# A change to a kernel

A Trainium2 kernel in raw Bass. Each change is traced through the code before it is run; then its result is given, and at the end why.

## The inputs

From the reference program:

~~~python
kernel_name = 'mk_macaron_d1_jaxref_r8_432e40'
_drawn_inputs = setup_inputs
def setup_inputs(seed: int=0):
    np.random.seed(seed)
    _w = jnp.asarray
    def _L0_attn_setup():
        import jax, jax.numpy as jnp
        import numpy as np
        B, S = (2, 128)
        HIDDEN = 256
        NUM_K, NUM_V = (16, 32)
        DK, DV = (128, 128)
        KCONV = 4
        EPS = 1e-06
        KEY_DIM = NUM_K * DK
        VAL_DIM = NUM_V * DV
        RATIO = NUM_V // NUM_K
        def _l2norm(x):
            return x * jax.lax.rsqrt(jnp.sum(x * x, axis=-1, keepdims=True) + 1e-06)
        key = jax.random.key(seed)
        ks = jax.random.split(key, 8)
        sc = lambda k, shape, s=0.02: jax.random.normal(k, shape, jnp.float32) * s
        return {'hidden_states': jax.random.normal(ks[0], (B, S, HIDDEN), jnp.float32), 'W_qkvz': sc(ks[1], (HIDDEN, 2 * KEY_DIM + 2 * VAL_DIM)), 'W_ba': sc(ks[2], (HIDDEN, 2 * NUM_V)), 'conv_weight': sc(ks[3], (2 * KEY_DIM + VAL_DIM, KCONV), 0.1), 'A_log': jnp.log(jax.random.uniform(ks[4], (NUM_V,), jnp.float32, 0.001, 16.0)), 'dt_bias': jnp.ones((NUM_V,), jnp.float32), 'norm_weight': jnp.ones((DV,), jnp.float32), 'W_out': sc(ks[5], (VAL_DIM, HIDDEN))}
    _L0_attn_in = _L0_attn_setup()
    def _L0_ffn_setup():
        import jax, jax.numpy as jnp
        import numpy as np
        E = 8
        TOP_K = 2
        D = 256
        M = 896
        B, S = (2, 256)
        key = jax.random.key(seed)
        kx, kg, k1, k2, k3 = jax.random.split(key, 5)
        x = jax.random.normal(kx, (B, S, D), dtype=jnp.float32)
        gate_w = jax.random.normal(kg, (D, E), dtype=jnp.float32) / np.sqrt(D)
        w1 = jax.random.normal(k1, (E, D, M), dtype=jnp.float32) / np.sqrt(D)
        w2 = jax.random.normal(k2, (E, M, D), dtype=jnp.float32) / np.sqrt(M)
        w3 = jax.random.normal(k3, (E, D, M), dtype=jnp.float32) / np.sqrt(D)
        return {'x': x, 'gate_w': gate_w, 'w1': w1, 'w2': w2, 'w3': w3}
    _L0_ffn_in = _L0_ffn_setup()
    _d = {'L0_attn_hidden_states': _L0_attn_in['hidden_states'], 'L0_attn_W_qkvz': _L0_attn_in['W_qkvz'], 'L0_attn_W_ba': _L0_attn_in['W_ba'], 'L0_attn_conv_weight': _L0_attn_in['conv_weight'], 'L0_attn_A_log': _L0_attn_in['A_log'], 'L0_attn_dt_bias': _L0_attn_in['dt_bias'], 'L0_attn_norm_weight': _L0_attn_in['norm_weight'], 'L0_attn_W_out': _L0_attn_in['W_out'], 'L0_ffn_gate_w': _L0_ffn_in['gate_w'], 'L0_ffn_w1': _L0_ffn_in['w1'], 'L0_ffn_w2': _L0_ffn_in['w2'], 'L0_ffn_w3': _L0_ffn_in['w3']}
    _x0 = _d['L0_attn_hidden_states']
    _d['L0_attn_hidden_states'] = jax.random.normal(jax.random.fold_in(jax.random.key(seed), 1), (8, 256, 256), dtype=_x0.dtype)
    del _x0
    return _d
def setup_inputs(seed=0):
    import zlib
    import numpy as np
    out = dict(_drawn_inputs(seed))
    spreads = {'L0_attn_dt_bias': (1.0, 0.6), 'L0_attn_norm_weight': (1.0, 0.6)}
    factors = {'L0_attn_W_ba': 8.0, 'L0_attn_A_log': 4.494}
    for name, (base, spread) in spreads.items():
        noise = np.random.default_rng([zlib.crc32(name.encode()), seed]).standard_normal(out[name].shape)
        drawn = base * np.exp(spread * noise) if base else spread * noise
        out[name] = jnp.asarray(drawn.astype(out[name].dtype))
    for name, factor in factors.items():
        out[name] = (out[name] * factor).astype(out[name].dtype)
    return out
~~~

## The kernel

This version passes the check below. Parts that the changes do not touch are left out, as marked.

~~~python
from contextlib import ExitStack
import concourse.bass as bass
from concourse import mybir
F32 = mybir.dt.float32
I32 = mybir.dt.int32
U32 = mybir.dt.uint32
ALU = mybir.AluOpType
ACT = mybir.ActivationFunctionType
AX_X = mybir.AxisListType.X
P = 128
BATCH, SEQ, D = 8, 256, 256
T = BATCH * SEQ
# ... lines 13 to 23 left out
HV = NV // NK
BP = BATCH // 2
UNITS = NK * BP
Q4 = 4
N8 = Q4 * HV
UT = Q4 * P
# ... lines 30 to 39 left out
def at_least(eng, semaphore, value):
    if isinstance(value, int) and value <= 0:
        return
    eng.wait_ge(semaphore, value)
class Pools:
# ... lines 45 to 50 left out
    def ps(self, name, shape):
        return self.ctx.enter_context(self.nc.psum_tensor(self.prefix + name, shape, F32))
# ... lines 53 to 72 left out
def build_constants(nc, c, x_dram, x):
    with nc.Block() as block:
# ... lines 75 to 78 left out
        def _(pool):
# ... lines 80 to 88 left out
            step(g.memset(c["half"][:], 0.5))
# ... lines 90 to 106 left out
def build_norm(nc, c, x, xn, xnT, prefix):
    ctx = ExitStack()
    with ctx:
# ... lines 110 to 113 left out
        turned = [[r.ps(f"turned{g}{k}", [P, 512]) for k in range(KD)] for g in range(2)]
# ... lines 115 to 163 left out
def build_ffn(nc, c, x, xnT, gate_w, w1, w2, w3, rows_in, sums, prefix, first):
    ctx = ExitStack()
    with ctx:
# ... lines 167 to 176 left out
        with routing:
# ... lines 178 to 203 left out
            ps_logits = q.ps("ps_logits", [P, NT, E])
            ps_rank = q.ps("ps_rank", [P, 2, NT, E])
            ps_token = q.ps("ps_token", [P, 2, TILES])
# ... lines 207 to 230 left out
            with nc.Block() as block:
# ... lines 232 to 263 left out
                def _(dve):
# ... lines 265 to 270 left out
                    def over_e(ap):
                        return ap.unsqueeze(2).to_broadcast([P, NT, E])
# ... lines 273 to 289 left out
                    each = c["iota"][:, 0:E].unsqueeze(1).to_broadcast([P, NT, E])
# ... lines 291 to 309 left out
                    first_tile = base[:, 0:E].unsqueeze(1).to_broadcast([P, NT, E])
# ... lines 311 to 321 left out
                    def over(ap, part, width):
                        return ap.rearrange("p t k -> p (t k)")[:, part].unsqueeze(2).to_broadcast([P, part.stop - part.start, width])
                    for k in range(2):
                        part = slice(NT * k, NT * k + NT)
                        every = c["iota"][:, 0:TILES].unsqueeze(1).to_broadcast([P, NT, TILES])
# ... lines 327 to 329 left out
                        for j in range(2):
                            part = slice(NT * k + 8 * j, NT * k + 8 * j + 8)
                            every = columns[:].unsqueeze(1).to_broadcast([P, 8, P])
                            v.tensor_tensor(at_place[:, part, :], every, over(place[:], part, P), ALU.is_equal).then_inc(hots_ready, 1)
                    tile = c["iota"][:, 0:TILES].unsqueeze(2).to_broadcast([P, TILES, E - 1])
                    end = base[:, 1:E].unsqueeze(1).to_broadcast([P, TILES, E - 1])
# ... lines 336 to 362 left out
        with experts:
# ... lines 364 to 369 left out
            ps_up = [[q.ps(f"ps_up{hf}{k}", [P, 512]) for k in range(2)] for hf in range(2)]
            ps_hT = [q.ps(f"ps_hT{k}", [P, 512]) for k in range(2)]
            ps_xT = q.ps("ps_xT", [P, 512])
            ps_y = q.ps("ps_y", [P, 512])
# ... lines 374 to 392 left out
            with nc.Block() as block:
# ... lines 394 to 427 left out
                def _(pe):
                    te = nc.tensor
                    def turn_x(i, b):
                        pe.wait_ge(rows_loaded[b], 16 * (i + 1))
                        at_least(pe, xT_ready, RING * i + b)
                        for k in range(KD):
                            last = te.transpose(ps_xT[:, P * k:P * k + P], xg[b][:, P * k:P * k + P], c["ident"][:])
                        last.then_inc(x_turned, 1)
                    def up(i, b, hf, off):
# ... lines 437 to 440 left out
                        for w in range(2):
                            for k in range(KD):
                                last = te.matmul(ps_up[hf][w][:, 0:MH], xgT[b][:, k, :],
# ... lines 444 to 446 left out
                    def turn_h(i, b):
                        t = RING * i + b
                        pe.wait_ge(h_ready, 2 * t + 2)
                        for j in range(MJ):
                            if j % 4 == 0:
                                at_least(pe, hT_ready[j // 4], t)
                            last = te.transpose(ps_hT[j // 4][:, P * (j % 4):P * (j % 4) + P], h[b][:, P * j:P * j + P],
# ... lines 454 to 456 left out
                    def down(i, b, off):
# ... lines 458 to 461 left out
                        for j in range(MJ):
                            last = te.matmul(ps_y[:, 0:D], hT[b][:, j, :],
# ... lines 464 to 552 left out
def build(nc, x_in, W_qkvz, W_ba, conv_weight, A_log, dt_bias, norm_weight, W_out, gate_w, w1, w2, w3, out,
          parts=("ffn", "attention", "ffn")):
    ctx = ExitStack()
    with ctx:
# ... lines 557 to 560 left out
        c = {name: r.sb(name, shape, dtype) for name, shape, dtype in (
            ("ident", [P, P], F32), ("eps_p", [P, Q4], F32), ("ones", [P, P], F32), ("le", [P, P], F32),
            ("lt", [P, P], F32), ("gt", [P, P], F32), ("minus_half", [P, NT], F32), ("half", [P, NT], F32), ("minus_one", [P, NT], F32),
# ... lines 564 to 582 left out
def attention_front(nc, c, x, xnT, pending, tab, W_ba, A_log, dt_bias, steps_kept, steps_stored, begin_loads):
    ctx = ExitStack()
    with ctx:
# ... lines 586 to 600 left out
        turned = [[q.ps(f"turned{g}{k}", [P, 512]) for k in range(KD)] for g in range(2)]
        ps_ba = [q.ps(f"ps_ba{k}", [P, NT // 2, 4 * NK]) for k in range(2)]
# ... lines 603 to 613 left out
        with nc.Block() as block:
# ... lines 615 to 640 left out
            def _(pe):
                def turn(group):
# ... lines 643 to 649 left out
                def project(group):
# ... lines 651 to 657 left out
                for group in range(4):
                    turn(group)
                    if group:
                        project(group - 1)
                project(3)
# ... lines 663 to 693 left out
            def _(dve):
# ... lines 695 to 715 left out
                def split(k):
                    src = ps_ba[k][:].rearrange("p t (k c v) -> p k t c v", c=2, v=HV)
                    ts = slice(8 * k, 8 * k + 8)
                    for h in range(HV):
                        v.tensor_scalar(b[:, :, ts, h], src[:, :, :, 0, h], -1.0, 80.0, ALU.mult, ALU.min).then_inc(chain, 1)
                        dt = row_all[:, 1, :].rearrange("p (k v) -> p k v", v=HV)[:, :, h]
                        v.tensor_tensor(a[:, :, ts, h], src[:, :, :, 1, h],
                                        dt.unsqueeze(2).to_broadcast([P, NK, 8]), ALU.add).then_inc(chain, 1)
# ... lines 724 to 748 left out
                for h in range(HV):
                    big = row_all[:, 0, :].rearrange("p (k v) -> p k v", v=HV)[:, :, h]
                    link(v.tensor_tensor(a[:, :, :, h], ln4[:, :, :, h], big.unsqueeze(2).to_broadcast([P, NK, NT]),
# ... lines 752 to 758 left out
                link(v.tensor_scalar(tab["minus_start"][:], tab["from_start"][:], -1.0, None, ALU.mult))
STAGE = {
    "load_qk": 12, "proj_qk": 12, "conv_qk": 12, "gate_qk": 12,
    "load_steps": 11, "turn": 11, "ks": 11, "scales": 11, "diag": 11, "products": 11, "scan": 11, "mix": 11,
    "spill": 11,
    "blocks_in": 7,
    "blocks": 6, "low": 6,
    "blocks_out": 2, "load_c": 2, "load_t": 2,
    "load_vz": 1, "proj_v": 1, "conv_v": 1, "gate_v": 1, "z": 1, "z_gate": 1, "turns": 1, "turn_copies": 1,
    "inv_x": 1, "inv_n": 1,
    "load_d": 0, "inv_last": 0,
    "solve": -1, "weigh": -1, "state": -1, "copy_state": -1, "on_state": -1, "from_state": -1, "output": -1,
    "join": -1, "lift": -1,
    "norm": -2, "norm_scale": -2, "shape": -2,
    "y_turn": -3, "y_copy": -3, "project": -3, "add": -3, "load_wo": -3, "out_weights": -3,
}
COUNTS = (3, 2, 2, 2, 2, 2, 1, 0, 2, 1, 1, 0, 2, 1, 1, 0)
STEPS = sum(COUNTS)
UP_READ = sum(COUNTS[:4 * 1 + 3])
FIRST, AFTER = -max(STAGE.values()), -min(STAGE.values())
FILL_SP_ORDER = (("blocks_out",), ("load_wo",), ("load_t",), ("load_vz",), ("load_steps",), ("blocks_in",),
                 ("load_d",), ("load_qk",), ("load_c",), ("spill",))
FILL_PE_ORDER = (("proj_qk", 0), ("proj_qk", 1), ("state",), ("project", 0), ("on_state", 0), ("proj_v", 2),
                 ("project", 1), ("z", 0), ("on_state", 1), ("products", 0), ("y_turn", 0), ("turn", 1), ("inv_n",),
                 ("inv_x", 32), ("solve", 0), ("y_turn", 1), ("proj_v", 3), ("turns", 0), ("inv_last",),
                 ("output", 0), ("turn", 0), ("inv_x", 64), ("solve", 1), ("z", 1), ("products", 1), ("output", 1),
                 ("turns", 1))
FILL_ACT_ORDER = (("conv_v", 2), ("turn_copies", 0), ("turn_copies", 1), ("lift",), ("weigh", 0), ("z_gate", 0),
                  ("z_gate", 1), ("turn", 1), ("turn", 0), ("inv_n",), ("conv_v", 3), ("conv_qk", 0), ("gate_v", 2),
                  ("copy_state",), ("y_copy", 0), ("weigh", 1), ("norm",), ("y_copy", 1), ("conv_qk", 1),
                  ("gate_qk", 0), ("from_state",), ("gate_v", 3), ("inv_last",), ("gate_qk", 1), ("ks",))
FILL_DVE_ORDER = (("conv_v", 2), ("blocks", 0), ("add", 0), ("conv_v", 3), ("join",), ("blocks", 1), ("conv_qk", 0),
                  ("blocks", 2), ("conv_qk", 1), ("scan",), ("inv_x", 32), ("mix", 0), ("shape",), ("mix", 1),
                  ("inv_x", 64), ("blocks", 3), ("from_state",), ("add", 1))
FILL_POOL_ORDER = (("norm_scale",), ("scales",), ("diag",), ("low",), ("out_weights",))
SP_ORDER = (("load_wo",), ("blocks_out",), ("load_c",), ("load_d",), ("load_steps",), ("load_t",), ("blocks_in",),
            ("spill",), ("load_qk",), ("load_vz",))
PE_ORDER = (("inv_x", 32), ("solve", 0), ("proj_qk", 0), ("state",), ("inv_n",), ("proj_qk", 1), ("y_turn", 0),
            ("on_state", 0), ("on_state", 1), ("inv_x", 64), ("turn", 1), ("y_turn", 1), ("project", 0), ("turn", 0),
            ("project", 1), ("proj_v", 2), ("proj_v", 3), ("solve", 1), ("inv_last",), ("products", 0),
            ("products", 1), ("z", 0), ("turns", 0), ("z", 1), ("turns", 1), ("output", 0), ("output", 1))
ACT_ORDER = (("weigh", 0), ("norm",), ("copy_state",), ("conv_qk", 0), ("inv_n",), ("y_copy", 0), ("conv_qk", 1),
             ("from_state",), ("turn", 1), ("y_copy", 1), ("turn", 0), ("inv_last",), ("conv_v", 2), ("conv_v", 3),
             ("weigh", 1), ("ks",), ("gate_v", 2), ("gate_v", 3), ("turn_copies", 0), ("gate_qk", 0),
             ("turn_copies", 1), ("z_gate", 0), ("lift",), ("z_gate", 1), ("gate_qk", 1))
DVE_ORDER = (("inv_x", 32), ("blocks", 0), ("blocks", 1), ("conv_qk", 0), ("conv_qk", 1), ("inv_x", 64), ("add", 0),
             ("from_state",), ("add", 1), ("blocks", 2), ("blocks", 3), ("conv_v", 2), ("conv_v", 3), ("scan",),
             ("mix", 0), ("mix", 1), ("shape",), ("join",))
POOL_ORDER = (("scales",), ("diag",), ("out_weights",), ("norm_scale",), ("low",))
DRAIN_SP_ORDER = (("load_wo",), ("blocks_out",), ("load_c",), ("load_steps",), ("load_qk",), ("load_t",),
                  ("load_d",), ("blocks_in",), ("load_vz",), ("spill",))
DRAIN_PE_ORDER = (("solve", 0), ("inv_last",), ("inv_x", 32), ("state",), ("on_state", 0), ("on_state", 1),
                  ("y_turn", 0), ("solve", 1), ("y_turn", 1), ("proj_qk", 0), ("project", 0), ("turn", 1),
                  ("turn", 0), ("proj_qk", 1), ("project", 1), ("proj_v", 2), ("proj_v", 3), ("products", 0),
                  ("inv_n",), ("z", 0), ("inv_x", 64), ("products", 1), ("turns", 0), ("turns", 1), ("z", 1),
                  ("output", 0), ("output", 1))
DRAIN_ACT_ORDER = (("weigh", 0), ("copy_state",), ("from_state",), ("y_copy", 0), ("y_copy", 1), ("norm",),
                   ("turn", 1), ("turn", 0), ("conv_v", 2), ("conv_v", 3), ("conv_qk", 0), ("gate_v", 2), ("inv_n",),
                   ("weigh", 1), ("ks",), ("gate_v", 3), ("conv_qk", 1), ("turn_copies", 0), ("gate_qk", 0),
                   ("gate_qk", 1), ("z_gate", 0), ("z_gate", 1), ("inv_last",), ("turn_copies", 1), ("lift",))
DRAIN_DVE_ORDER = (("from_state",), ("inv_x", 32), ("blocks", 0), ("add", 0), ("conv_qk", 0), ("blocks", 1),
                   ("add", 1), ("conv_v", 2), ("conv_v", 3), ("scan",), ("inv_x", 64), ("mix", 0), ("mix", 1),
# ... lines 821 to 823 left out
def build_attention(nc, c, x, xnT, pending, W_qkvz, W_ba, conv_weight, A_log, dt_bias, norm_weight, W_out):
    ctx = ExitStack()
    with ctx:
# ... lines 827 to 829 left out
        tab.update({n: r.sb("t_" + n, [P, UNITS * Q4]) for n in ("vscale", "q_eps")})
# ... lines 831 to 859 left out
        qk = [r.sb(f"qk{k}", [P, 2, UT]) for k in range(2)]
        vT = r.sb("vT", [P, HV, UT])
        squares = r.sb("squares", [P, Q4, P])
# ... lines 863 to 868 left out
        ks_made = r.sb("ks_made", [P, Q4, P])
        mt = [r.sb(f"mt{k}", [P, N8, P]) for k in range(2)]
        pt = [r.sb(f"pt{k}", [P, N8, P]) for k in range(2)]
        ks = [r.sb(f"ks{k}", [P, Q4, P]) for k in range(2)]
        late_qk = [r.sb(f"late_qk{k}", [P, 2, 2, P]) for k in range(2)]
        vr = [r.sb(f"vr{k}", [P, N8, P]) for k in range(2)]
        zs = [r.sb(f"zs{k}", [P, N8, P]) for k in range(4)]
        inv = [r.sb(f"inv{k}", [P, N8, 64]) for k in range(2)]
        invT = [r.sb(f"invT{k}", [P, N8, P]) for k in range(3)]
        xb32 = r.sb("xb32", [P, N8, 32])
        xb64 = r.sb("xb64", [P, N8, 64])
        wv = r.sb("wv", [P, N8, P])
        state = r.sb("state", [P, Q4, P])
        o_state = r.sb("o_state", [P, Q4, P])
        y = [r.sb(f"y{k}", [P, N8, P]) for k in range(2)]
        yT = r.sb("yT", [P, N8, P])
        osum = [r.sb(f"osum{k}", [P, N8]) for k in range(2)]
        up = r.sb("up", [P, BLK, BLK])
        w_ups = [r.sb(f"w_up{k}", [P, BLK, BLK]) for k in range(2)]
        w_low = r.sb("w_low", [P, BLK, BLK])
# ... lines 889 to 896 stand in the diff
        pt_kept = dram("pt_kept", (UNITS * P, N8 * P))
        ks_kept = dram("ks_kept", (UNITS * P, Q4 * P))
        qk_kept = dram("qk_kept", (UNITS * P, 4, P))
        blocks_kept = dram("blocks_kept", (NK * 2 * P, BLK * BLK))
# ... lines 901 to 907 stand in the diff
                 "u_psum", "w_ready", "s_psum", "s_ready", "ks0_psum", "qs0_psum", "rhs_ready", "o_state_ready",
                 "o_psum", "joined", "lifted", "squared", "shape_step", "shape_ready", "y_ready", "y_turned", "yT_ready",
                 "out_psum", "added", "pool_passed")
        s = {n: r.sem(n) for n in names}
        s.update({n: r.dma_sem(n) for n in ("steps_loaded", "blocks_loaded",
                                            "blocks_stored")})
        s.update({n: [r.dma_sem(f"{n}{k}") for k in range(2)] for n in ("spilled", "c_loaded", "d_loaded")})
        s["t_loaded"] = [r.dma_sem(f"t_loaded{k}") for k in range(3)]
        SPILL, CL, TL, DL = 16 * 4, 16 * 4, 16 * 4, 16 * 3
        def two(u):
            return u[1] % 2
        def idx(u):
            return BP * u[0] + u[1]
        def of_two(u):
            return 2 * u[0] + u[1] // 2 + 1
        def shift(u, by):
            t = u[1] + by
            return u[0] + t // BP, t % BP
        def seen(u, at, of):
            return min(max(idx(u) - STAGE[at[0]] + STAGE[of[0]] + (BEFORE[of] < BEFORE[at]), 0), UNITS)
        def channels(u, ct):
            return qk[two(u)][:, ct, :] if ct < 2 else vT[:, ct - 2, :]
        def per_unit(name, u):
            return tab[name][:, bass.ds(N8 * idx(u), N8)]
        def per_chunk(name, u):
            return tab[name][:, bass.ds(Q4 * idx(u), Q4)]
# ... lines 934 to 946 left out
        with nc.Block() as block:
            @block.sync
            def _(sp):
# ... lines 950 to 955 left out
                def load_steps(u):
                    at_least(sp, s["decay_ready"], idx(u))
# ... lines 958 to 960 left out
                    sp.dma_start(steps_e[:], row.to_broadcast([P, N8 * P])).then_inc(s["steps_loaded"], 16)
# ... lines 962 to 972 left out
                def spill(u):
                    done = s["spilled"][two(u)]
                    sp.wait_ge(s["qk_ready"], 2 * idx(u) + 2)
                    late = qk[two(u)][:].rearrange("p a (b c m) -> p (a b) c m", b=2, c=2)[:, :, 1, :]
# ... lines 977 to 979 left out
                    sp.wait_ge(s["pt_ready"], idx(u) + 1)
                    sp.dma_start(unit_rows(pt_kept, u), pt_made[:].rearrange("p n m -> p (n m)")).then_inc(done, 16)
                    sp.wait_ge(s["mt_ready"], idx(u) + 1)
# ... lines 983 to 1009 left out
                        q, o = slice(BLK * a, BLK * a + BLK), BLK * (a % 2)
                        sp.dma_start(inv[two(u)][q, :, o:o + BLK], block_rows(u, 1, a)).then_inc(done, 16)
                def load_t(u):
                    sp.wait_ge(s["blocks_stored"], 32 * (u[0] + 1))
                    at_least(sp, s["u_psum"], 2 * (idx(u) - 2))
                    for a in range(P // BLK):
                        q = slice(BLK * a, BLK * a + BLK)
                        sp.dma_start(invT[idx(u) % 3][q, :, q], block_rows(u, 0, a)).then_inc(s["t_loaded"][idx(u) % 3], 16)
                def load_d(u):
                    done = s["d_loaded"][two(u)]
                    sp.wait_ge(s["spilled"][two(u)], SPILL * of_two(u))
                    at_least(sp, s["o_psum"], 2 * (idx(u) - 1))
                    sp.dma_start(pt[two(u)][:].rearrange("p n m -> p (n m)"), unit_rows(pt_kept, u)).then_inc(done, 16)
                    sp.dma_start(ks[two(u)][:].rearrange("p n m -> p (n m)"), unit_rows(ks_kept, u)).then_inc(done, 16)
                    sp.dma_start(late_qk[two(u)][:].rearrange("p a b m -> p (a b) m"), unit_rows(qk_kept, u)).then_inc(done, 16)
                walk((FILL_SP_ORDER, SP_ORDER, DRAIN_SP_ORDER), {"load_qk": load_qk, "load_vz": load_vz, "load_wo": load_wo, "spill": spill,
                          "blocks_in": blocks_in, "blocks_out": blocks_out, "load_c": load_c, "load_t": load_t,
                          "load_d": load_d, "load_steps": load_steps})
            @block.tensor
            def _(pe):
                te = nc.tensor
# ... lines 1031 to 1037 stand in the diff
                    at_least(pe, s["v_ready"], 2 * seen(u, me, ("turns", 0)) - 1)
# ... lines 1039 to 1045 stand in the diff
                    at_least(pe, s["ss_done"], 2 * seen(u, me, ("turn", 0)))
                    at_least(pe, s["v_ready"], 2 * seen(u, me, ("turns", 1)))
                    at_least(pe, s["o_state_ready"], seen(u, me, ("on_state", 1)))
                    at_least(pe, s["yT_ready"], 2 * seen(u, me, ("y_turn", 1)))
                def proj_qk(u, ct):
                    if ct == 0:
                        pe.wait_ge(qk_loaded[u[0] % 2], QKL * (u[0] // 2 + 1))
                    me = ("proj_qk", ct)
                    at_least(pe, s["qk_free"], 2 * idx(u) - 1 + ct)
                    at_least(pe, s["z_free"], 2 * seen(u, me, ("z", ct)) - 1 + ct)
                    at_least(pe, s["added"], 2 * seen(u, me, ("project", ct)) - 1 + ct)
                    for k in range(KD):
                        last = te.matmul(proj_bank[ct][:], w_qk[u[0] % 2][:, k, ct * P:(ct + 1) * P],
                                         xnT[:, k, UT * u[1]:UT * u[1] + UT], start=(k == 0), stop=(k == KD - 1))
                    last.then_inc(s["qk_projected"], 1)
                def proj_v(u, ct):
                    v = ct - 2
                    if v == 0:
                        pe.wait_ge(vz_loaded, VZL * (u[0] + 1))
                    me = ("proj_v", ct)
                    at_least(pe, s["qk_free"], 2 * seen(u, me, ("proj_qk", v)) - 1 + v)
                    at_least(pe, s["z_free"], 2 * seen(u, me, ("z", v)) - 1 + v)
                    at_least(pe, s["added"], 2 * seen(u, me, ("project", v)) - 1 + v)
                    for k in range(KD):
                        last = te.matmul(proj_bank[v][:], w_vz[:, k, v * P:(v + 1) * P],
                                         xnT[:, k, UT * u[1]:UT * u[1] + UT], start=(k == 0), stop=(k == KD - 1))
                    last.then_inc(s["v_projected"], 1)
                def z(u, half):
                    me = ("z", half)
                    pe.wait_ge(s["v_free"], 2 * idx(u) + 1 + half)
                    at_least(pe, s["qk_free"], 2 * seen(u, me, ("proj_qk", half)) - 1 + half)
                    at_least(pe, s["added"], 2 * seen(u, me, ("project", half)) - 1 + half)
                    for t in range(2):
                        for k in range(KD):
                            last = te.matmul(proj_bank[half][:, 256 * t:256 * t + 256],
                                             xnT[:, k, bass.ds(UT * u[1] + P * (2 * half + t), P)],
                                             w_vz[:, k, 2 * P:4 * P], start=(k == 0), stop=(k == KD - 1))
                    last.then_inc(s["z_projected"], 1)
                def turn(u, a):
                    pe.wait_ge(s["qk_ready"], 2 * idx(u) + 2)
                    (bank1_read if a else bank3_read)(u, ("turn", a))
                    for t in range(Q4):
# ... lines 1088 to 1102 stand in the diff
                    for t in (2 * half, 2 * half + 1):
                        for v in range(HV):
                            n = HV * t + v
                            last = te.transpose(gen[1 + 2 * half][:, P * (n % 4):P * (n % 4) + P],
                                                vT[:, v, P * t:P * t + P], c["ident"][:])
                    last.then_inc(s["v_turned"], 1)
                def last_of(u, n):
                    return te.matmul(inv_bank[1][0:64, 64 * n:64 * n + 64], xb64[64:P, n, :], invT[idx(u) % 3][64:P, n, 64:P],
                                     start=True, stop=True)
                def inv_x(u, b):
                    m, w = mt[two(u)], inv[two(u)]
                    if b == 32:
                        pe.wait_ge(s["c_loaded"][two(u)], CL * of_two(u))
                        at_least(pe, s["x_ready"], 2 * idx(u))
                        for n in range(N8):
                            te.matmul(inv_bank[0][32:64, 32 * n:32 * n + 32], m[0:32, n, 32:64], w[0:32, n, 0:32], start=True, stop=True)
                            last = te.matmul(inv_bank[0][96:P, 32 * n:32 * n + 32], m[64:96, n, 96:P], w[64:96, n, 0:32],
                                             start=True, stop=True, tile_position=(64, 96))
                        last.then_inc(s["x_psum"], 1)
                        return
# ... lines 1123 to 1125 left out
                    for n in range(N8):
# ... lines 1127 to 1130 left out
                        x64 = te.matmul(inv_bank[0][64:P, 64 * n:64 * n + 64], m[0:64, n, 64:P], w[0:64, n, :], start=True, stop=True)
                    x64.then_inc(s["x_psum"], 1)
                def inv_n(u):
# ... lines 1134 to 1137 left out
                    for n in range(N8):
                        at = slice(32 * n, 32 * n + 32)
                        te.matmul(inv_bank[1][32:64, at], w[32:64, n, 32:64], xb32[32:64, n, :], start=True, stop=True)
                        te.matmul(inv_bank[1][0:32, at], xb32[32:64, n, :], w[32:64, n, 32:64], start=True, stop=True)
                        last = te.matmul(inv_bank[1][64:96, at], xb32[96:P, n, :], w[96:P, n, 96:P], start=True, stop=True,
# ... lines 1143 to 1153 left out
                def solve(u, ch):
# ... lines 1155 to 1159 left out
                    bank0_read(u, ("solve", ch))
                    for b in range(2):
                        for v in range(HV):
                            n, m = 4 * b + 2 * ch + v, 2 * b + v
                            last = te.matmul(gen[0][:, P * m:P * m + P], invT[idx(u) % 3][:, n, :], vr[two(u)][:, n, :],
                                             start=True, stop=True)
                    last.then_inc(s["u_psum"], 1)
                def state_(u):
# ... lines 1168 to 1170 left out
                    for b in range(2):
                        for v in range(HV):
                            last = te.matmul(gen[1][:, P * (2 * b + v):P * (2 * b + v) + P], ks[two(u)][:, 2 * b + v, :],
                                             wv[:, 4 * b + v, :], start=True, stop=True)
                    last.then_inc(s["s_psum"], 1)
                def on_state(u, of):
                    pe.wait_ge(s["s_ready"], idx(u) + 1)
                    (bank3_read if of else bank2_read)(u, ("on_state", of))
                    for b in range(2):
                        last = te.matmul(gen[2 + of][:, 256 * b:256 * b + 256], late_qk[two(u)][:, 1 - of, b, :],
                                         state[:, 2 * b:2 * b + 2, :].rearrange("p n m -> p (n m)"), start=True, stop=True)
                    last.then_inc(s["qs0_psum" if of else "ks0_psum"], 1)
                def output(u, ch):
                    pe.wait_ge(s["d_loaded"][two(u)], DL * of_two(u))
                    pe.wait_ge(s["w_ready"], 2 * idx(u) + 1 + ch)
                    (bank2_read if ch else bank1_read)(u, ("output", ch))
                    for b in range(2):
                        for v in range(HV):
                            n, m = 4 * b + 2 * ch + v, 2 * b + v
                            last = te.matmul(gen[1 + ch][:, P * m:P * m + P], pt[two(u)][:, n, :], wv[:, n, :],
                                             start=True, stop=True)
                    last.then_inc(s["o_psum"], 1)
                def y_turn(u, half):
                    pe.wait_ge(s["y_ready"], idx(u) + 1)
                    (bank3_read if half else bank1_read)(u, ("y_turn", half))
                    for m in range(4):
                        last = te.transpose(gen[1 + 2 * half][:, P * m:P * m + P], y[two(u)][:, 4 * half + m, :], c["ident"][:])
                    last.then_inc(s["y_turned"], 1)
                def project(u, half):
                    me = ("project", half)
                    pe.wait_ge(s["yT_ready"], 2 * idx(u) + half + 1)
                    if half == 0:
                        pe.wait_ge(s["w_out_ready"], u[0] + 1)
                    at_least(pe, s["qk_free"], 2 * seen(u, me, ("proj_qk", half)) - 1 + half)
                    at_least(pe, s["v_free"], 2 * seen(u, me, ("proj_v", 2 + half)) - 1 + half)
                    at_least(pe, s["z_free"], 2 * seen(u, me, ("z", half)) - 1 + half)
                    at_least(pe, s["added"], 2 * idx(u) - 1 + half)
                    for t in range(2):
                        for v in range(HV):
                            last = te.matmul(proj_bank[half][:, 256 * t:256 * t + 256], yT[:, 2 * (2 * half + t) + v, :],
                                             w_out[u[0] % 2][:, v, :], start=(v == 0), stop=(v == HV - 1))
                    last.then_inc(s["out_psum"], 1)
                walk((FILL_PE_ORDER, PE_ORDER, DRAIN_PE_ORDER), {"proj_qk": proj_qk, "proj_v": proj_v, "z": z, "turn": turn,
                          "products": products, "turns": turns,
                          "inv_x": inv_x, "inv_n": inv_n, "inv_last": inv_last,
                          "solve": solve, "state": state_, "on_state": on_state, "output": output, "y_turn": y_turn,
                          "project": project})
            @block.scalar
            def _(act):
# ... lines 1220 to 1226 stand in the diff
                    v = ct - 2
                    act.wait_ge(s["v_projected"], 2 * idx(u) + v + 1)
                    at_least(act, s["v_turned"], 2 * idx(u))
                    sc.activation(channels(u, ct), proj_bank[v][:], ACT.Copy, scale=taps_v[:, v, 3:4]).then_inc(s["acc_v"], 1)
                def gate_qk(u, ct):
                    act.wait_ge(s["qk_free"], 2 * idx(u) + ct + 1)
                    sc.activation(channels(u, ct), channels(u, ct), ACT.Silu).then_inc(s["qk_ready"], 1)
                def gate_v(u, ct):
                    v = ct - 2
                    act.wait_ge(s["v_free"], 2 * idx(u) + v + 1)
                    sc.activation(channels(u, ct), channels(u, ct), ACT.Silu).then_inc(s["v_gated"], 1)
                def z_gate(u, half):
                    act.wait_ge(s["z_projected"], 2 * idx(u) + 1 + half)
                    at_least(act, s["y_ready"], idx(u) - 3)
                    sc.activation(zs[u[1]][:, 4 * half:4 * half + 4, :].rearrange("p n m -> p (n m)"), proj_bank[half][:],
                                  ACT.Silu).then_inc(s["z_free"], 1)
                def turn(u, a):
                    act.wait_ge(s["qk_turned"], 2 * idx(u) + 2 - a)
                    at_least(act, s["ss_done"], 2 * idx(u) + 1 - a)
                    at_least(act, s["b_ready"], idx(u) - 1)
                    src = gen[1 if a else 3]
                    for t in range(Q4):
# ... lines 1249 to 1251 left out
                def ks_(u):
                    act.wait_ge(s["qk_turned"], 2 * idx(u) + 1)
                    act.wait_ge(s["kscale_ready"], idx(u) + 1)
                    at_least(act, s["spilled"][1 - two(u)], SPILL * of_two(shift(u, -1)))
                    for b in range(2):
                        for v in range(HV):
                            last = sc.activation(ks_made[:, 2 * b + v, :], gen[1][:, 2 * P * b:2 * P * b + P], ACT.Copy,
                                                 scale=small[two(u)][:, 24 + 4 * b + v:25 + 4 * b + v])
                    last.then_inc(s["k_ready"], 1)
                def turn_copies(u, half):
                    act.wait_ge(s["v_turned"], 2 * idx(u) + half + 1)
                    act.wait_ge(s["vscale_ready"], idx(u) + 1)
                    at_least(act, s["u_psum"], 2 * (idx(u) - 1))
                    for t in (2 * half, 2 * half + 1):
                        last = sc.activation(vr[two(u)][:, 2 * t:2 * t + 2, :].rearrange("p n m -> p (n m)"),
                                             gen[1 + 2 * (t // 2)][:, 256 * (t % 2):256 * (t % 2) + 256],
                                             ACT.Copy, scale=tab["vscale"][:, bass.ds(Q4 * idx(u) + t, 1)])
                    last.then_inc(s["v_ready"], 1)
                def inv_n(u):
                    act.wait_ge(s["n_psum"], idx(u) + 1)
                    sc.copy(inv[two(u)][32:64, :, 0:32], inv_bank[1][32:64, 0:256].rearrange("p (n m) -> p n m", m=32)).then_inc(s["n_copied"], 1)
                    for q in (slice(0, 32), slice(64, 96)):
                        last = sc.copy(invT[idx(u) % 3][q, :, q.start + 32:q.start + 64],
                                       inv_bank[1][q, 0:256].rearrange("p (n m) -> p n m", m=32))
                    last.then_inc(s["n_copied_t"], 1)
                def inv_last(u):
                    act.wait_ge(s["last_psum"], idx(u) + 1)
                    sc.copy(invT[idx(u) % 3][0:64, :, 64:P], inv_bank[1][0:64, :].rearrange("p (n m) -> p n m", m=64)).then_inc(s["invT_ready"], 1)
                def weigh(u, ch):
                    act.wait_ge(s["u_psum"], 2 * idx(u) + ch + 1)
                    sc.copy(chunk(wv[:], ch), gen[0][:].rearrange("p (b v m) -> p b v m", b=2, v=HV)).then_inc(s["w_ready"], 1)
                def copy_state(u):
                    act.wait_ge(s["s_psum"], idx(u) + 1)
                    sc.copy(state[:].rearrange("p n m -> p (n m)"), gen[1][:]).then_inc(s["s_ready"], 1)
                def from_state(u):
                    act.wait_ge(s["qs0_psum"], idx(u) + 1)
                    at_least(act, s["joined"], idx(u))
                    for b in range(2):
                        for v in range(HV):
                            m = 2 * b + v
                            last = sc.activation(o_state[:, m, :], gen[3][:, P * m:P * m + P], ACT.Copy,
                                                 scale=tab["from_start"][:, bass.ds(N8 * idx(u) + 4 * b + 2 + v, 1)])
                    last.then_inc(s["o_state_ready"], 1)
                def lift(u):
                    act.wait_ge(s["o_psum"], 2 * idx(u) + 1)
                    at_least(act, s["y_turned"], 2 * (idx(u) - 1))
                    sc.copy(chunk(y[two(u)][:], 0), gen[1][:].rearrange("p (b v m) -> p b v m", b=2, v=HV)).then_inc(s["lifted"], 1)
# ... lines 1299 to 1306 left out
                def y_copy(u, half):
                    act.wait_ge(s["y_turned"], 2 * idx(u) + half + 1)
                    at_least(act, s["out_psum"], 2 * (idx(u) - 1) + half + 1)
                    sc.copy(yT[:, 4 * half:4 * half + 4, :].rearrange("p n m -> p (n m)"), gen[1 + 2 * half][:]).then_inc(s["yT_ready"], 1)
                walk((FILL_ACT_ORDER, ACT_ORDER, DRAIN_ACT_ORDER), {"conv_qk": conv_qk, "conv_v": conv_v, "gate_qk": gate_qk, "gate_v": gate_v,
                           "z_gate": z_gate, "turn": turn, "ks": ks_,
                           "turn_copies": turn_copies, "inv_n": inv_n,
# ... lines 1314 to 1316 left out
            def _(dve):
# ... lines 1318 to 1322 left out
                        ins = v_.scalar_tensor_tensor(out=dst[:, :, back:], in0=src[:, :, 0:SEQ - back],
                                                      scalar=taps[:, 3 - back:4 - back], in1=dst[:, :, back:],
                                                      op0=ALU.mult, op1=ALU.add)
                        if back < KCONV - 1:
                            ins.then_inc(s[step], 1)
                            dve.wait_ge(s[step], before + back)
                    return ins
                def conv_qk(u, ct):
                    dve.wait_ge(s["acc_qk"], 2 * idx(u) + ct + 1)
                    filter_rows(channels(u, ct), proj_bank[ct][:], taps_qk[u[0] % 2][:, ct, :], "step_qk",
                                4 * idx(u) + 2 * ct).then_inc(s["qk_free"], 1)
                def conv_v(u, ct):
                    v = ct - 2
                    dve.wait_ge(s["acc_v"], 2 * idx(u) + v + 1)
                    filter_rows(channels(u, ct), proj_bank[v][:], taps_v[:, v, :], "step_v",
                                4 * idx(u) + 2 * v).then_inc(s["v_free"], 1)
                def scan(u):
                    dve.wait_ge(s["steps_loaded"], 16 * (idx(u) + 1))
                    dve.wait_ge(s["diag_ready"], idx(u) + 1)
                    v_.tensor_tensor_scan(decay[:].rearrange("p n m -> p (n m)"), steps_e[:],
# ... lines 1343 to 1351 stand in the diff
                def blocks(u, piece):
                    kh, part = u
                    w_up = w_ups[kh % 2]
                    n = [STEPS * kh + sum(COUNTS[:4 * part + piece])]
                    if not COUNTS[4 * part + piece]:
                        return
                    at_least(dve, s["block_step"], n[0])
                    def mark(ins):
                        n[0] = n[0] + 1
                        ins.then_inc(s["block_step"], 1)
                    def link(ins):
                        mark(ins)
                        dve.wait_ge(s["block_step"], n[0])
                    def triple(at, rows, cols, deep):
                        return terms[:, at:at + rows * cols * deep].rearrange("p (j i k) -> p j i k", i=cols, k=deep)
                    def left(m, j, k, rows, cols, deep):
                        return m[:, j:j + rows, k:k + deep].unsqueeze(2).to_broadcast([P, rows, cols, deep])
                    def turned(m, i, k, rows, cols, deep):
                        return m[:, i:i + cols, k:k + deep].unsqueeze(1).to_broadcast([P, rows, cols, deep])
                    def right(m, k, i, rows, cols, deep):
                        return m[:, k:k + deep, i:i + cols].rearrange("p k i -> p i k").unsqueeze(1).to_broadcast([P, rows, cols, deep])
# ... lines 1373 to 1382 left out
                    def level_cols(b, pairs):
                        size = b * b
                        for p in pairs:
                            o = 2 * b * p
                            r_ = half_way[:, (p - pairs[0]) * size:(p - pairs[0] + 1) * size].rearrange("p (j k) -> p j k", k=b)
                            last = v_.tensor_tensor(triple((p - pairs[0]) * size * b, b, b, b),
                                                    r_.unsqueeze(2).to_broadcast([P, b, b, b]),
# ... lines 1390 to 1402 left out
                    def wide_cols(i, cols, deep):
                        r_ = half_way[:].rearrange("p (j k) -> p j k", k=16)[:, :, 0:deep]
                        return v_.tensor_tensor(triple(0, 16, cols, deep), r_.unsqueeze(2).to_broadcast([P, 16, cols, deep]),
# ... lines 1406 to 1445 left out
                def inv_x(u, b):
# ... lines 1447 to 1450 left out
                    v_.tensor_scalar(to[q], inv_bank[0][q, 0:N8 * b].rearrange("p (n m) -> p n m", m=b), -1.0, None,
                                     ALU.mult).then_inc(s["x_ready"], 1)
                def from_state(u):
                    dve.wait_ge(s["ks0_psum"], idx(u) + 1)
                    for b in range(2):
                        for v in range(HV):
                            n, m = 4 * b + 2 + v, 2 * b + v
                            last = v_.scalar_tensor_tensor(out=vr[two(u)][:, n, :], in0=gen[2][:, P * m:P * m + P],
# ... lines 1459 to 1461 left out
                def join(u):
# ... lines 1463 to 1465 left out
                    v_.tensor_tensor(chunk(y[two(u)][:], 1), gen[2][:].rearrange("p (b v m) -> p b v m", b=2, v=HV),
# ... lines 1467 to 1473 left out
                def add(u, half):
                    dve.wait_ge(s["out_psum"], 2 * idx(u) + half + 1)
                    t = Q4 * u[1] + 2 * half
                    dst = x[:, t:t + 2, :].rearrange("p t d -> p (t d)")
                    v_.tensor_tensor(dst, dst, proj_bank[half][:], ALU.add).then_inc(s["added"], 1)
                v_.memset(inv_bank[0][:], 0.0)
                walk((FILL_DVE_ORDER, DVE_ORDER, DRAIN_DVE_ORDER), {"conv_qk": conv_qk, "conv_v": conv_v, "mix": mix, "blocks": blocks,
                           "inv_x": inv_x, "scan": scan,
# ... lines 1482 to 1484 left out
            def _(pool):
# ... lines 1486 to 1508 left out
                def diag(u):
                    pool.wait_ge(s["b_ready"], idx(u) + 1)
                    at_least(pool, s["mt_ready"], idx(u))
                    at_least(pool, s["pt_ready"], idx(u))
                    apart()
                    g.affine_select(out=decay[:], in_=per_unit("b", u).unsqueeze(2).to_broadcast([P, N8, P]),
                                    compare_op=ALU.is_equal, fill=0.0, base=0, pattern=[[0, N8], [-1, P]],
                                    channel_multiplier=1).then_inc(s["diag_ready"], 1)
# ... lines 1517 to 1524 left out
                def scales(u):
# ... lines 1526 to 1535 left out
                    g.tensor_tensor(per_chunk("vscale", u), sm[:, 8:12], c["half"][:, 0:4], ALU.pow).then_inc(s["vscale_ready"], 1)
# ... lines 1537 to 1539 left out
                    g.tensor_tensor(per_unit("b", u).rearrange("p (t v) -> p t v", v=HV),
                                    per_unit("beta", u).rearrange("p (t v) -> p t v", v=HV),
                                    sm[:, 16:20].unsqueeze(2).to_broadcast([P, Q4, HV]), ALU.mult).then_inc(s["b_ready"], 1)
# ... lines 1543 to 1545 left out
                    g.tensor_tensor(sm[:, 24:32], per_unit("b", u), per_unit("to_end", u), ALU.mult).then_inc(s["kscale_ready"], 1)
                def norm_scale(u):
                    n = [2 * idx(u)]
                    ev = per_chunk("q_eps", u).unsqueeze(2).to_broadcast([P, Q4, HV])
# ... lines 1550 to 1583 left out
~~~

## The check

Each version is built for the chip and then run in the instruction-level simulator with its race detector on. The run must end, and the outputs must be finite and agree with the reference within bounds. A version can fail by a data race, a semaphore race, a deadlock, NaN or inf, wrong values, a read of memory that it has not written, or a refusal by the build. The simulator fills memory that was never written with NaN and refuses most reads of bytes that still belong to an earlier tile. The race detector takes semaphore waits and drains, with what follows from them, as order. Queue order serves between TensorE's matmuls and transposes, except in the row-tile case below; on another engine it does not order a compute instruction's write after an earlier compute instruction's read, whatever the distance. It also counts as data races, when nothing orders them, two engines on one PSUM bank and 32-partition quadrant, reads included; two matmuls from different row tiles of one tiling mode into one bank and quadrant; and two Pool instructions in which different Q7 cores both read or both write the same 16 partitions, the cores being counted from each operand's start partition. A wait on an engine's compute instruction covers its earlier compute instructions. Most reads of SBUF or PSUM bytes last written under another tensor's name are refused, padding included.

## Change 1, to the kernel above

~~~diff
--- before.py
+++ after.py
@@ -889,8 +889,10 @@
         terms = r.sb("terms", [P, 2048])
         half_way = r.sb("half_way", [P, 256])
         up_turned = r.sb("up_turned", [P, 16, 16])
-        bank = [r.ps(f"bank{k}", [P, 512]) for k in range(8)]
-        proj_bank, inv_bank, gen = bank[0:2], bank[2:4], bank[4:8]
+        bank = [r.ps(f"bank{k}", [P, 512]) for k in range(6)]
+        pair = r.ps("pair", [P, 2 * 512])
+        proj_bank, inv_bank = bank[0:2], bank[2:4]
+        gen = [pair[:, 0:512], bank[4], pair[:, 512:1024], bank[5]]
         def dram(name, shape):
             return nc.dram_tensor(name, shape, F32, kind="Internal").ap()
         mt_kept = dram("mt_kept", (NK * P, BP * N8, P))
@@ -901,7 +903,7 @@
         names = ("w_out_ready", "nw_ready", "qk_projected", "v_projected", "z_projected", "qk_free", "v_free", "z_free",
                  "acc_qk", "acc_v", "step_qk", "step_v", "qk_ready", "v_gated",
                  "ss_done", "scales_step", "vscale_ready", "b_ready",
-                 "kscale_ready", "diag_ready", "decay_ready", "kk_done", "kq_done", "mt_ready",
+                 "kscale_ready", "diag_ready", "decay_ready", "kk_kq_done", "mt_ready",
                  "pt_ready", "v_turned", "qk_turned", "v_ready", "k_ready", "block_step", "low_ready",
                  "inv_zeroed", "w_up_ready",
                  "x_psum", "x_ready", "n_psum", "n_copied", "n_copied_t", "last_psum", "invT_ready",
@@ -1031,7 +1033,8 @@
                 def bank0_read(u, me):
                     at_least(pe, s["w_ready"], 2 * seen(u, me, ("solve", 0)) - 1)
                     at_least(pe, s["w_ready"], 2 * seen(u, me, ("solve", 1)))
-                    at_least(pe, s["pt_ready"], seen(u, me, ("products", 1)))
+                    at_least(pe, s["mt_ready"], seen(u, me, ("products", 0)))
+                    at_least(pe, s["pt_ready"], seen(u, me, ("products", 0)))
                 def bank1_read(u, me):
                     at_least(pe, s["s_ready"], seen(u, me, ("state",)))
                     at_least(pe, s["k_ready"], seen(u, me, ("turn", 1)))
@@ -1039,7 +1042,8 @@
                     at_least(pe, s["lifted"], seen(u, me, ("output", 0)))
                     at_least(pe, s["yT_ready"], 2 * seen(u, me, ("y_turn", 0)) - 1)
                 def bank2_read(u, me):
-                    at_least(pe, s["mt_ready"], seen(u, me, ("products", 0)))
+                    at_least(pe, s["mt_ready"], seen(u, me, ("products", 1)))
+                    at_least(pe, s["pt_ready"], seen(u, me, ("products", 1)))
                     at_least(pe, s["rhs_ready"], seen(u, me, ("on_state", 0)))
                     at_least(pe, s["joined"], seen(u, me, ("output", 1)))
                 def bank3_read(u, me):
@@ -1088,15 +1092,14 @@
                         tt = slice(P * t, P * t + P)
                         last = te.transpose(gen[1 if a else 3][:, tt], qk[two(u)][:, a, tt], c["ident"][:])
                     last.then_inc(s["qk_turned"], 1)
-                def products(u, of):
-                    me = ("products", of)
+                def products(u, half):
+                    me = ("products", half)
                     pe.wait_ge(s["qk_ready"], 2 * idx(u) + 2)
-                    (bank0_read if of else bank2_read)(u, me)
-                    q, k = qk[two(u)][:, 0, :], qk[two(u)][:, 1, :]
-                    for t in range(Q4):
+                    (bank2_read if half else bank0_read)(u, me)
+                    for t in (2 * half, 2 * half + 1):
                         tt = slice(P * t, P * t + P)
-                        last = te.matmul(gen[0 if of else 2][:, tt], k[:, tt], q[:, tt] if of else k[:, tt], start=True, stop=True)
-                    last.then_inc(s["kq_done" if of else "kk_done"], 1)
+                        last = te.matmul(pair[:, 256 * t:256 * t + 256], qk[two(u)][:, 1, tt], qk[two(u)][:, :, tt], start=True, stop=True)
+                    last.then_inc(s["kk_kq_done"], 1)
                 def turns(u, half):
                     pe.wait_ge(s["v_gated"], 2 * idx(u) + 2)
                     (bank3_read if half else bank1_read)(u, ("turns", half))
@@ -1220,7 +1223,7 @@
                 sc = nc.scalar
                 def conv_qk(u, ct):
                     act.wait_ge(s["qk_projected"], 2 * idx(u) + ct + 1)
-                    at_least(act, s["kq_done"], idx(u) - 1)
+                    at_least(act, s["kk_kq_done"], 2 * (idx(u) - 1))
                     at_least(act, s["spilled"][two(u)], SPILL * (of_two(u) - 1))
                     sc.activation(channels(u, ct), proj_bank[ct][:], ACT.Copy, scale=taps_qk[u[0] % 2][:, ct, 3:4]).then_inc(s["acc_qk"], 1)
                 def conv_v(u, ct):
@@ -1343,9 +1346,10 @@
                                           decay[:].rearrange("p n m -> p (n m)"), 0.0, ALU.mult, ALU.add).then_inc(s["decay_ready"], 1)
                 def mix(u, of):
                     dve.wait_ge(s["decay_ready"], idx(u) + 1)
-                    dve.wait_ge(s["kq_done" if of else "kk_done"], idx(u) + 1)
+                    dve.wait_ge(s["kk_kq_done"], 2 * idx(u) + 2)
                     at_least(dve, s["spilled"][1 - two(u)], SPILL * of_two(shift(u, -1)))
-                    both = gen[0 if of else 2][:].rearrange("p (t m) -> p t m", m=P).unsqueeze(2).to_broadcast([P, Q4, HV, P])
+                    kq_kk = pair[:].rearrange("p (t a m) -> p t a m", a=2, m=P)
+                    both = kq_kk[:, :, 0 if of else 1, :].unsqueeze(2).to_broadcast([P, Q4, HV, P])
                     v_.tensor_tensor((pt_made if of else mt_made)[:].rearrange("p (t v) m -> p t v m", v=HV), both,
                                      decay[:].rearrange("p (t v) m -> p t v m", v=HV),
                                      ALU.mult).then_inc(s["pt_ready" if of else "mt_ready"], 1)
~~~

### Trace

1. Hunks in order.
   - Allocation: `bank` shrinks to 6, and `pair` is [P, 1024] F32 (two banks). `gen[0]` and `gen[2]` become the halves of `pair`; `gen[1]` and `gen[3]` become `bank[4]` and `bank[5]`.
   - Names: `kk_done` and `kq_done` become `kk_kq_done`.
   - `bank0_read`: waits on `mt_ready` and `pt_ready` for `("products", 0)`.
   - `bank2_read`: the same pair for `("products", 1)`.
   - `products(u, half)`: half 0 writes tiles 0,1 in `gen[0]`, half 1 writes tiles 2,3 in `gen[2]`, each matmul with N=256.
   - ACT `conv_qk`: waits `kk_kq_done` at `2 * (idx(u) - 1)`.
   - DVE `mix`: waits `2 * idx(u) + 2` and reads both banks of `pair`.

2. Space and addresses. 6 + 2 = 8 banks of 2 KiB, the whole 16 KiB. Six one-bank tensors come first, so `pair` starts at a bank boundary. Each matmul output is 256 fp32 = 1 KiB: t=0 at bytes 0, t=1 at 1024, t=2 at 2048, t=3 at 3072. None crosses a bank, so the Trainium skill's (PSUM page) limit of one bank per matmul holds.

3. Values. The stationary operand is `qk[two(u)][:, 1, tt]` (k), and the moving one is `qk[two(u)][:, :, tt]`, q then k, 2 x 128 columns. Columns 256t..+128 hold k.T q, and the next 128 hold k.T k. `mix` views `(t a m)` and takes `0 if of else 1`: `pt_made` gets kq and `mt_made` gets kk, as before. The DVE operand has steps 256, 0, 1 with one PSUM input, which is legal. Each matmul has `start=True` and nothing accumulates across them, so clearing bits of the bank loses no data.

4. Is the moving operand's free shape (2,128) against an output of 256 refused? The element counts agree, and the instruction takes a multi-dimensional pattern. No printed line shows a refusal.

5. Semaphore counts. Unit u gives `kk_kq_done` 2·idx+1 and 2·idx+2, both from TensorE in order. `mix` waits 2·idx+2, which covers both halves. For `conv_qk` at unit 2, the wait is 2, so unit 0's products are done before `qk[0]` is rewritten. Unit 63 waits 124, i.e. unit 61. Right.

6. Bank conflicts. Writers of `gen[0]` are solve 0, solve 1 and products 0; readers are ACT `weigh` and DVE `mix`. `bank0_read` covers both mixes and both weighs. Writers of `gen[2]` are on_state 0, output 1 and products 1; its readers are all on DVE. `bank2_read` covers them. Can `weigh` read `gen[0]` beside a `mix`? Solve waits for the earlier mixes, and products 0 waits for the earlier weighs, so no.

7. The order of PE work now matters, because `seen` adds `BEFORE[of] < BEFORE[at]`. The definitions of `BEFORE` and `walk` are left out. The natural reading is positions in `PE_ORDER`, with step s running unit s + STAGE. In `PE_ORDER`: solve 0, solve 1, inv_last, products 0, products 1, output 1. So products 0 at step s waits for `w_ready` ≥ 2·(idx − 11 − 1 + 1) = 2s, the `weigh` 1 of the same step. Formerly, of the two products steps, only products 1 had that wait.

8. Steady step, s=20. ACT before `weigh` 1: weigh 0, norm, copy_state, conv_qk, inv_n, y_copy, from_state, turn, inv_last, conv_v. The PE partners of these (solve 0, state, proj_qk, inv_n, y_turn, on_state 1, turn, inv_x 64, proj_v) all stand before products 0. DVE `from_state` stands before `mix`, so `rhs_ready` for products 1 comes. `joined` is needed only from the previous step. No cycle.

9. Fill. `FILL_PE_ORDER` has products 0 before solve 0. Does products 0 wait for a later solve? Only if a fill step has s ≥ 1. The same list has inv_n before inv_x 32, both stage 1 on one unit, and inv_n reads the `xb32` that inv_x 32 leads to. The starting kernel passes, so fill must end before s = -1. There `seen` of solve is 0 and no wait is made. In fill, `mix` 0 now needs products 1, behind turn 1 and turn 0; these wait on earlier units' reads by ACT, not on this mix. Closed.

10. Drain. `DRAIN_PE_ORDER` runs: solve 0, inv_last, inv_x 32, ..., solve 1, ..., proj_v 3, products 0, inv_n, z 0, inv_x 64, products 1. `DRAIN_ACT_ORDER` runs: ..., gate_v 2, inv_n, weigh 1, ks. Is a drain step possible in which products is active? Products is active while s + 11 ≤ 63, so s ≤ 52.

11. Trace s = 52 under the drain lists. PE reaches products 0 for unit 63. `bank0_read` asks for `w_ready` ≥ 2·52 = 104. Unit 51's `weigh` 1 gives the 104th increment. ACT must pass `inv_n` for unit 53 first: `act.wait_ge(s["n_psum"], idx(u) + 1)`, 54. That increment comes from PE `inv_n` for unit 53, which stands after products 0. PE waits for ACT, ACT for PE: a cycle. Before the change products 0 called `bank2_read`, which has no `w_ready`, and the wait sat on products 1, after inv_n.

12. Does the drain begin at s = 52? `walk` is left out. The printed orders bound it. In the DVE drain list `add` 0 precedes `conv_qk` 0, while PE `project` 0 waits for `qk_free` of the same step's proj_qk 0. With stage 12 active that would hang, so drain starts no earlier than s = 52, the first step in which stage 12 has run out. That is also the natural boundary.

13. Evidence for exactly 52: the stage 11 entries in the drain lists agree across engines. ACT ks precedes turn_copies 0, which fits PE turns 0 waiting for `k_ready`; turn 1 and turn 0 follow y_copy; from_state precedes mix. The stage 12 entries do not agree. Lists made for steps where stage 11 still runs look like this. A drain from s = 53 on would have no products and no cycle.

14. Weighing. Arithmetic, layout, counts and bank guards close in the steady part. The one fault is the moved `w_ready` wait on products 0 in the drain order, a PE/ACT cycle met at s = 52 on every schedule if the drain list serves that step. The unseen `walk` leaves doubt. The forecast is a deadlock. Were it a pass, the riskiest access would be `mix` reading both banks, closed by the two reads in `bank0_read` and `bank2_read`.

Verdict before the run: it deadlocks (chance of passing: 32 in 100).

### Result

The version deadlocked.

~~~text
DeadlockException: Deadlock detected!
simulate(): machine quiescent with 9 timeline(s) still parked — deadlock:
  Core 0: PE waits for ACT, ACT waits for PE.
  The program has branches, so an instruction said to be still to come may never run.
  Core 0: PE is stuck at I-19089 (EventSemaphore, just before kernel.py:1101): at_w_ready (Sem214) is 103 and must be >= 104. ACT I-27067 (TensorCopy, kernel.py:1285) would add 1, but comes 3 instructions after I-27063, where ACT is stuck; 24 more instructions would add to it.
  Core 0: ACT is stuck at I-27063 (TensorCopy, kernel.py:1275): at_n_psum (Sem208) is 53 and must be >= 54. PE I-19118 (Matmult, kernel.py:1145) would add 1, but comes 27 instructions after I-19089, where PE is stuck; 10 more instructions would add to it.
  Core 0: DVE is stuck at I-32548 (EventSemaphore, just before kernel.py:1455): at_x_psum (Sem206) is 107 and must be >= 108. PE I-19144 (Matmult, kernel.py:1134) would add 1, but comes 49 instructions after I-19089, where PE is stuck; 20 more instructions would add to it.
  Core 0: SP is stuck at I-5323 (DMACopy, kernel.py:981): at_k_ready (Sem201) is 63 and must be >= 64. ACT I-27074 (Activation, kernel.py:1261) would add 1, but comes 8 instructions after I-27063, where ACT is stuck.
  Core 0: PL is stuck at I-35203 (EventSemaphore, 
~~~

## Trying a fix

Step 11 found it. PE stands at products 0 with `w_ready` 103 of 104; ACT stands at `inv_n` with `n_psum` 53 of 54, ahead of the `weigh` 1 that gives 104. The repair must issue PE `inv_n` before products 0 in `DRAIN_PE_ORDER`; the bank guard has to stay.

~~~diff
--- before.py
+++ after.py
@@ -810,6 +810,6 @@
 DRAIN_PE_ORDER = (("solve", 0), ("inv_last",), ("inv_x", 32), ("state",), ("on_state", 0), ("on_state", 1),
                   ("y_turn", 0), ("solve", 1), ("y_turn", 1), ("proj_qk", 0), ("project", 0), ("turn", 1),
-                  ("turn", 0), ("proj_qk", 1), ("project", 1), ("proj_v", 2), ("proj_v", 3), ("products", 0),
-                  ("inv_n",), ("z", 0), ("inv_x", 64), ("products", 1), ("turns", 0), ("turns", 1), ("z", 1),
+                  ("turn", 0), ("proj_qk", 1), ("project", 1), ("proj_v", 2), ("proj_v", 3), ("inv_n",),
+                  ("products", 0), ("z", 0), ("inv_x", 64), ("products", 1), ("turns", 0), ("turns", 1), ("z", 1),
                   ("output", 0), ("output", 1))
 DRAIN_ACT_ORDER = (("weigh", 0), ("copy_state",), ("from_state",), ("y_copy", 0), ("y_copy", 1), ("norm",),
~~~

With `inv_n` first, ACT gets `n_psum` 54, passes `inv_n` and runs `weigh` 1, whose `u_psum` comes from the earlier solve 1. Products 0 then passes, and DVE gets its `x_psum` before `mix`. The users of `gen[0]` and `gen[2]` keep their relative order, so the `seen` counts stay valid. No space or count changes. The risk is a left-out wait in PE `inv_n`, or a race that the deadlock hid; both look unlikely. Chance of passing: 91 in 100.

The patched version passed the check.

The pass confirms that issuing `inv_n` ahead of products 0 removes the cycle, and no race or wrong value showed behind it; the patched version was not run on a chip. This is a cure: every guard and the whole change stay. It gives up products 0 running before `inv_n` in the drain. The try's "must" was too strong: by the printed lists the cycle could also be mended in `DRAIN_ACT_ORDER`, by putting `weigh` 1 ahead of `inv_n`; that was not run.

## Why change 1 failed

The deciding rule comes from the code and the message: each engine's waits hold back its later instructions, so a guard must be satisfiable without any work queued behind it on the same engine. In the starting kernel products 0 called `bank2_read`, which has no `w_ready`; of the two products steps only products 1, behind `inv_n` in the drain, called `bank0_read`. A chip would hang too: the Trainium skill's page on debugging hangs lists unsatisfiable semaphore waits as a cause.

The trace in hindsight. Steps 10 and 11 decided it, and both hold. Steps 7, 9, 12 and 13 rested on the left-out `walk` and `BEFORE`; the two counts that step 11 worked out are those in the message, which bears out its reading of `seen` and that step 52 is walked with the drain lists. The doubt in step 4 about the (2,128) moving operand is settled by the pass of the patched version. That pass also bears out the values, counts and bank guards of steps 3, 5 and 6, and the check found no second fault behind the first.

To carry over. When a producer is moved to another PSUM bank, its guard brings along that bank's other readers. Trace each newly acquired wait through every issue order, drain included, and check that the engine which must satisfy it is not itself waiting for something queued later on the producer's engine.
